# A change to a kernel

A Trainium2 kernel in Tile for eight cores. Each change is traced through the code before it is run; then its result is given, and at the end why.

## The inputs

From the reference program:

~~~python
kernel_name = 'mk_macaron_d1_jaxref_r8_4dd77e'
~~~

The reference program's inputs, by name, type and shape, before any split over the cores:

~~~text
L0_attn_x: bfloat16 [8, 512, 128]
L0_attn_w_q: bfloat16 [128, 128]
L0_attn_w_k: bfloat16 [128, 128]
L0_attn_w_v: bfloat16 [128, 128]
L0_attn_w_o: bfloat16 [128, 128]
L0_attn_rel_emb: bfloat16 [65, 8]
L0_ffn_Wg: bfloat16 [8, 128, 512]
L0_ffn_Wu: bfloat16 [8, 128, 512]
L0_ffn_Wd: bfloat16 [8, 512, 128]
~~~

## The kernel

This version passes the check below.

~~~python
import numpy as np
import ml_dtypes
import concourse.bass as bass
from concourse import mybir
ACT = mybir.ActivationFunctionType
ALU = mybir.AluOpType
BF = mybir.dt.bfloat16
F32 = mybir.dt.float32
L, C, H, D, E, F = 512, 128, 16, 8, 8, 512
NB = L // 128
def input_shard_spec():
    return {"L0_attn_x": (("core_a", "core_b", "hbm"), None, None)}
def _bf(a):
    return np.ascontiguousarray(a).astype(ml_dtypes.bfloat16)
def _consts():
    p = np.arange(128)
    ident = np.eye(128)
    inv = 1.0 / 10000.0 ** (np.arange(0, D, 2) / D)
    ang = np.arange(L)[None, :] * inv[(p % D) // 2][:, None]
    trig = np.stack([np.cos(ang), np.sin(ang)], 1).astype(np.float32)
    same_d = (p[:, None] % 8 == p[None, :] % 8) * 1.0
    mask16 = (p[:, None] // 8 == np.arange(16)[None, :]) * 1.0
    maskq4 = ((p[:, None] // 8) % 4 == np.arange(4)[None, :]) * 1.0
    hmask = (p[:, None] // 8 == np.arange(16)[None, :]) * 1.0
    sel = np.zeros((128, 4, 32))
    for c in range(4):
        for q in range(4):
            for d in range(8):
                sel[32 * c + 8 * q + d, c, d] = 1.0
    bsel = np.zeros((128, 128))
    for i in range(4):
        bsel[32 * i + 8, 32 * i:32 * i + 32] = 1.0
    a1 = np.zeros((128, 64))
    for j in range(32):
        a1[32 - j, j] += 1.0
        a1[0, j] -= 1.0
        a1[j + 1, 32 + j] += 1.0
        a1[0, 32 + j] -= 1.0
    cb = np.concatenate([ident, same_d, sel.reshape(128, 128), bsel, a1, mask16], 1)
    cf = np.concatenate([hmask, maskq4, mask16], 1)
    return _bf(cb), cf.astype(np.float32), trig.reshape(128, 2 * L)
def kernel(tc, ins, outs):
    nc = tc.nc
    PE, DVE, SC, GP = nc.tensor, nc.vector, nc.scalar, nc.gpsimd
    cb_np, cf_np, trig_np = _consts()
    cb_d = nc.inline_tensor(cb_np, name="cst_bf")
    cf_d = nc.inline_tensor(cf_np, name="cst_f32")
    trig_d = nc.inline_tensor(trig_np, name="cst_trig")
    x_d = ins["L0_attn_x"]
    out_d = outs[0]
    WR = 272
    d_r = nc.dram_tensor("scr_r", [128 * WR], BF)
    d_t = nc.dram_tensor("scr_t", [128 * 1280], BF)
    d_j = nc.dram_tensor("scr_j", [256], BF)
    with tc.sbuf_pool(name="cst", bufs=1) as cst, tc.sbuf_pool(name="wrk", bufs=1) as wrk:
        x0 = cst.tile([128, NB, C], BF, name="x0")
        nc.sync.dma_start(out=x0[:], in_=x_d[0].rearrange("(b p) c -> p b c", p=128))
        cb = cst.tile([128, cb_np.shape[1]], BF, name="cb")
        nc.scalar.dma_start(out=cb[:], in_=cb_d[:, :])
        ident, same_d = cb[:, 0:128], cb[:, 128:256]
        sel = cb[:, 256:384].rearrange("p (c r) -> p c r", c=4)
        bsel, a1 = cb[:, 384:512], cb[:, 512:576]
        wg, wu, wd = [], [], []
        for e in range(E):
            g = cst.tile([128, F], BF, name=f"wg{e}")
            u = cst.tile([128, F], BF, name=f"wu{e}")
            d = cst.tile([128, 4, C], BF, name=f"wd{e}")
            nc.sync.dma_start(out=g[:], in_=ins["L0_ffn_Wg"][e])
            nc.scalar.dma_start(out=u[:], in_=ins["L0_ffn_Wu"][e])
            nc.sync.dma_start(out=d[:], in_=ins["L0_ffn_Wd"][e].rearrange("(j p) c -> p j c", p=128))
            wg.append(g), wu.append(u), wd.append(d)
        cf = cst.tile([128, 36], F32, name="cf")
        nc.sync.dma_start(out=cf[:], in_=cf_d[:, :])
        hmask, maskq4, mask16 = cf[:, 0:16], cf[:, 16:20], cf[:, 20:36]
        trig = cst.tile([128, 2, L], F32, name="trig")
        nc.sync.dma_start(out=trig[:], in_=trig_d[:, :].rearrange("p (t l) -> p t l", t=2))
        wqkvo = cst.tile([128, 4, C], BF, name="wqkvo")
        for i, n in enumerate("qkvo"):
            nc.sync.dma_start(out=wqkvo[:, i, :], in_=ins[f"L0_attn_w_{n}"][:, :])
        rel = cst.tile([33, D], BF, name="rel")
        nc.sync.dma_start(out=rel[:], in_=ins["L0_attn_rel_emb"][0:33, :])
        rel0 = cst.tile([128, D], BF, name="rel0")
        nc.sync.dma_start(out=rel0[:], in_=ins["L0_attn_rel_emb"][0:1, :].to_broadcast([128, D]))
        wT = cst.tile([128, 5, C], BF, name="wT")
        wop = cst.tile([128, 4, C], BF, name="wop")
        rw = cst.tile([128, WR], BF, name="rw")
        tw = cst.tile([128, 1280], BF, name="tw")
        vs = cst.tile([128, NB, H, 32], BF, name="vs")
        def layernorm(xs, psum, tag, nm):
            st = wrk.tile([128, NB, 6], F32, name=f"st{nm}")
            mv = wrk.tile([128, NB, 2], F32, name=f"mv{nm}")
            rs = wrk.tile([128, NB], F32, name=f"rs{nm}")
            xh = wrk.tile([128, NB, C], BF, name=f"xh{nm}")
            xT = wrk.tile([128, L], BF, name=f"xT{nm}")
            tp = psum.tile([128, L], BF, name=f"tp{nm}", tag=tag)
            for b in range(NB):
                DVE.bn_stats(out=st[:, b], in_=xs[:, b])
                DVE.bn_aggr(out=mv[:, b], in_=st[:, b])
            DVE.tensor_scalar(rs[:], mv[:, :, 1], 1e-5, None, ALU.add)
            SC.activation(rs[:], rs[:], ACT.Ln)
            SC.activation(rs[:], rs[:], ACT.Exp, scale=-0.5)
            for b in range(NB):
                DVE.tensor_scalar(xh[:, b], xs[:, b], mv[:, b, 0:1], rs[:, b:b + 1], ALU.subtract, ALU.mult)
                PE.transpose(tp[:, b * 128:(b + 1) * 128], xh[:, b], ident)
            SC.copy(out=xT[:], in_=tp[:])
            return xT
        def ffn(xs, dst, nm):
            with tc.psum_pool(name=f"pf{nm}", bufs=3) as ps, tc.psum_pool(name=f"py{nm}", bufs=1) as py, tc.sbuf_pool(name=f"sf{nm}", bufs=3) as sf:
                xT = layernorm(xs, ps, "g", nm)
                y = py.tile([128, NB, C], F32, name="y")
                pend = None
                def down(e, j, h):
                    for b in range(NB):
                        first = e == 0 and j == 0 and b == 0
                        last = e == E - 1 and j == 3
                        PE.matmul(y[:, b], lhsT=h[:, b * 128:(b + 1) * 128], rhs=wd[e][:, j], start=first, stop=last, skip_group_check=True)
                for e in range(E):
                    for j in range(4):
                        pg = ps.tile([128, L], F32, name="pg", tag="g")
                        pu = ps.tile([128, L], F32, name="pu", tag="u")
                        PE.matmul(pg[:], lhsT=wg[e][:, j * 128:(j + 1) * 128], rhs=xT[:], start=True, stop=True)
                        PE.matmul(pu[:], lhsT=wu[e][:, j * 128:(j + 1) * 128], rhs=xT[:], start=True, stop=True)
                        s = sf.tile([128, L], BF, name="s")
                        h = sf.tile([128, L], BF, name="h")
                        SC.activation(s[:], pg[:], ACT.Silu)
                        DVE.tensor_tensor(h[:], pu[:], s[:], ALU.mult)
                        if pend:
                            down(*pend)
                        pend = (e, j, h)
                down(*pend)
                DVE.scalar_tensor_tensor(dst[:], y[:], 0.5, xs[:], ALU.mult, ALU.add)
        with tc.psum_pool(name="pprep", bufs=1) as pp:
            wps = pp.tile([128, 4, C], BF, name="wps")
            for i in range(3):
                PE.transpose(wps[:, i], wqkvo[:, i], ident)
            DVE.tensor_scalar(wT[:, 0], wps[:, 0], float(D) ** -0.5, None, ALU.mult)
            DVE.tensor_copy(wT[:, 2], wps[:, 1])
            DVE.tensor_copy(wT[:, 4], wps[:, 2])
            for k in (0, 2):
                src = wT[:, k].rearrange("p (a t) -> p a t", t=2)
                dst = wT[:, k + 1].rearrange("p (a t) -> p a t", t=2)
                DVE.tensor_scalar(dst[:, :, 0], src[:, :, 1], -1.0, None, ALU.mult)
                DVE.tensor_copy(dst[:, :, 1], src[:, :, 0])
            wopad = wrk.tile([128, H, 32], BF, name="wopad")
            GP.memset(wopad[:], 0.0)
            GP.tensor_copy(wopad[:, :, 0:D], wqkvo[:, 3].rearrange("p (h d) -> p h d", h=H))
            for g in range(4):
                PE.transpose(wps[:, g], wopad[:, 4 * g:4 * g + 4].rearrange("p a b -> p (a b)"), ident)
            DVE.tensor_copy(wop[:], wps[:])
            GP.memset(vs[:], 0.0)
            GP.memset(vs[:, :, :, D:D + 1], 1.0)
            zero = wrk.tile([128, 1280], BF, name="zero")
            GP.memset(zero[:], 0.0)
            nc.sync.dma_start(out=d_r[:].rearrange("(p f) -> p f", p=128), in_=zero[:, 0:WR])
            nc.sync.dma_start(out=d_t[:].rearrange("(p f) -> p f", p=128), in_=zero[:])
            relrep = wrk.tile([33, 16, D], BF, name="relrep")
            DVE.tensor_copy(relrep[:], rel[:].unsqueeze(1).to_broadcast([33, 16, D]))
            pr = pp.tile([128, 32], F32, name="pr")
            PE.matmul(pr[:], lhsT=relrep[:].rearrange("p a b -> p (a b)"), rhs=a1[0:33, 32:64], start=True, stop=True)
            xr = wrk.tile([128, 32], BF, name="xr")
            DVE.tensor_copy(xr[:], pr[:])
            pj = pp.tile([32, D], F32, name="pj")
            PE.matmul(pj[:], lhsT=a1[0:33, 0:32], rhs=rel[:], start=True, stop=True)
            xj = wrk.tile([32, D], BF, name="xj")
            DVE.tensor_copy(xj[:], pj[:])
            nc.sync.dma_start(out=bass.AP(d_r, 113, [[8 * WR + 1, 16], [WR, 8], [1, 32]]), in_=xr[:])
            nc.sync.dma_start(out=rw[:], in_=d_r[:].rearrange("(p f) -> p f", p=128))
            nc.sync.dma_start(out=d_j[:].rearrange("(j d) -> j d", d=D), in_=xj[:])
            nc.sync.dma_start(out=bass.AP(d_t, 0, [[1288, 128], [1, 256]]), in_=bass.AP(d_j, 0, [[0, 128], [1, 256]]))
            nc.sync.dma_start(out=tw[:], in_=d_t[:].rearrange("(p f) -> p f", p=128))
        x1 = cst.tile([128, NB, C], F32, name="x1")
        ffn(x0, x1, "a")
        x2 = cst.tile([128, NB, C], F32, name="x2")
        with tc.psum_pool(name="pbig", bufs=2) as pb, tc.psum_pool(name="psm", bufs=2) as ps, tc.sbuf_pool(name="sa", bufs=1) as sa, tc.sbuf_pool(name="sp", bufs=3) as sp:
            xT = layernorm(x1, ps, "ctx", "n")
            qk = []
            for k in (0, 2):
                pq = pb.tile([128, 2, L], F32, name="pq", tag="s")
                for t in range(2):
                    PE.matmul(pq[:, t], lhsT=wT[:, k + t], rhs=xT[:], start=True, stop=True)
                tt = sp.tile([128, 2, L], F32, name="tt")
                DVE.tensor_tensor(tt[:], pq[:], trig[:], ALU.mult)
                r = sa.tile([128, L], BF, name=f"rot{k}")
                GP.tensor_tensor(r[:], tt[:, 0], tt[:, 1], ALU.add)
                qk.append(r)
            qT, kT = qk
            pv = ps.tile([128, NB, H, D], F32, name="pv", tag="rb")
            for b in range(NB):
                PE.matmul(pv[:, b].rearrange("p h d -> p (h d)"), lhsT=xT[:, b * 128:(b + 1) * 128], rhs=wT[:, 4], start=True, stop=True)
            for b in range(NB):
                DVE.tensor_tensor(vs[:, b, :, 0:D], pv[:, b], rel0[:].unsqueeze(1).to_broadcast([128, H, D]), ALU.add)
            qbd = sa.tile([128, H, L], BF, name="qbd")
            qb16 = sa.tile([128, H, L], BF, name="qb16")
            for h in range(H):
                DVE.tensor_scalar(qbd[:, h], qT[:], hmask[:, h:h + 1], None, ALU.mult)
            for h in range(0, H, 2):
                pr = pb.tile([128, 2, L], F32, name="pr", tag="s")
                for t in range(2):
                    PE.matmul(pr[:, t], lhsT=same_d, rhs=qbd[:, h + t], start=True, stop=True)
                DVE.tensor_tensor(
                    qb16[:, h:h + 2].rearrange("p t (a q) -> p (t a) q", q=16),
                    pr[:].rearrange("p t (a q) -> p (t a) q", q=16),
                    mask16.unsqueeze(1).to_broadcast([128, 64, 16]),
                    ALU.mult,
                )
            for qb in range(NB):
                q0 = qb * 128
                ctx = ps.tile([128, 4, 128], F32, name="ctx", tag="ctx")
                rb = ps.tile([128, 8, H, 4], F32, name="rb", tag="rb")
                rstart = [True] * 4
                for kb in range(qb + 1):
                    pt = sp.tile([128, H, 128], BF, name="pt")
                    ms = range(8) if kb == qb else (range(2) if kb == qb - 1 else ())
                    for hh in range(2):
                        S = pb.tile([128, 8, 128], F32, name="S", tag="s")
                        for t in range(2):
                            g = 2 * hh + t
                            PE.matmul(S[:, 4 * t:4 * t + 4], lhsT=kT[:, kb * 128:kb * 128 + 128], rhs=qbd[:, 4 * g:4 * g + 4, q0:q0 + 128], start=True, stop=len(ms) == 0, skip_group_check=True)
                        for m in ms:
                            c0 = (144 if kb == qb else 16) - 16 * m
                            for t in range(2):
                                g = 2 * hh + t
                                PE.matmul(S[:, 4 * t:4 * t + 4, 16 * m:16 * m + 16], lhsT=rw[:, c0:c0 + 128], rhs=qb16[:, 4 * g:4 * g + 4, q0 + 16 * m:q0 + 16 * m + 16], start=False, stop=m == ms[-1], skip_group_check=True)
                        ph = pt[:, 8 * hh:8 * hh + 8]
                        SC.activation(ph, S[:], ACT.Exp)
                        if kb == qb:
                            GP.affine_select(ph, ph, [[0, 8], [1, 128]], ALU.is_ge, 0.0, base=0, channel_multiplier=-1)
                    for h in range(H):
                        g, i = h // 4, h % 4
                        PE.matmul(ctx[32 * i:32 * i + 32, g], lhsT=vs[:, kb, h], rhs=pt[:, h], start=kb == 0 and g == 0, stop=False, skip_group_check=True)
                    for m4 in range(len(ms) * 4):
                        b, c = m4 // 4, m4 % 4
                        t0 = (4 * m4 + (0 if kb == qb else 128)) * D
                        PE.matmul(rb[32 * c:32 * c + 32, b], lhsT=tw[:, t0:t0 + 32], rhs=pt[:, :, 4 * m4:4 * m4 + 4], start=rstart[c], stop=kb == qb, skip_group_check=True)
                        rstart[c] = False
                mm = sp.tile([128, 8, H, 4], BF, name="mm")
                DVE.tensor_tensor(mm[:].rearrange("p b h q -> p (b h) q"), rb[:].rearrange("p b h q -> p (b h) q"), maskq4.unsqueeze(1).to_broadcast([128, 128, 4]), ALU.mult)
                for c in range(4):
                    for i in range(4):
                        PE.matmul(
                            ctx[32 * i:32 * i + 32].rearrange("p g (b c q) -> p g b c q", b=8, c=4)[:, :, :, c, :],
                            lhsT=sel[:, c],
                            rhs=mm[:].rearrange("p b (g i) q -> p g i b q", i=4)[:, :, i],
                            start=False, stop=c == 3, skip_group_check=True,
                        )
                cs = sp.tile([128, 4, 128], BF, name="cs")
                SC.copy(out=cs[:], in_=ctx[:])
                lb = ps.tile([128, 4, 128], F32, name="lb", tag="rb")
                PE.matmul(lb[:], lhsT=bsel, rhs=cs[:], start=True, stop=True)
                rl = sp.tile([128, 4, 128], F32, name="rl")
                DVE.reciprocal(rl[:], lb[:])
                cn = sp.tile([128, 4, 128], BF, name="cn")
                DVE.tensor_tensor(cn[:], cs[:], rl[:], ALU.mult)
                ao = ps.tile([128, C], F32, name="ao", tag="ctx")
                for g in range(4):
                    PE.matmul(ao[:], lhsT=cn[:, g], rhs=wop[:, g], start=g == 0, stop=g == 3)
                DVE.tensor_tensor(x2[:, qb], ao[:], x1[:, qb], ALU.add)
        yo = cst.tile([128, NB * C], BF, name="yo")
        ffn(x2, yo[:].rearrange("p (b c) -> p b c", b=NB), "b")
        every = cst.tile([128, 8, NB * C], BF, name="every")
        with tc.collective(replica_groups=[list(range(8))], shared_outs=[every[:]], sems=1) as cc:
            (recv,) = cc.sems
            cc.remote_dma_broadcast_einops(every[:], yo[:], remote_sem=recv, repeat="R p f -> S p R f")
            cc.wait_inc(recv, 16, acquire=[every[:]])
        for r in range(8):
            eng = nc.sync if r % 2 == 0 else nc.scalar
            eng.dma_start(out=out_d[r].rearrange("(b p) c -> p b c", p=128), in_=every[:, r].rearrange("p (b c) -> p b c", b=NB))
~~~

## The check

Each version is built for the chip and then run in the instruction-level simulator with its race detector on. The run must end, and the outputs must be finite and agree with the reference within bounds. A version can fail by a data race, a semaphore race, a deadlock, NaN or inf, wrong values, a read of memory that it has not written, or a refusal by the build. The simulator fills memory that was never written with NaN and refuses most reads of bytes that still belong to an earlier tile. Tile gives a tile its slot at its first write; tiles of one tag take their slots in the order in which the code first writes them, while other ready work may be reordered; a deadlock over slots is found when the kernel is built.

## Change 1, to the kernel above

~~~diff
--- before.py
+++ after.py
@@ -6,27 +6,32 @@
 ALU = mybir.AluOpType
 BF = mybir.dt.bfloat16
 F32 = mybir.dt.float32
+I32 = mybir.dt.int32
 L, C, H, D, E, F = 512, 128, 16, 8, 8, 512
 NB = L // 128
+HL = L // 2
 def input_shard_spec():
     return {"L0_attn_x": (("core_a", "core_b", "hbm"), None, None)}
 def _bf(a):
     return np.ascontiguousarray(a).astype(ml_dtypes.bfloat16)
 def _consts():
     p = np.arange(128)
-    ident = np.eye(128)
+    d, j4, c4, h16 = p % 8, (p // 8) % 4, p // 32, p // 8
     inv = 1.0 / 10000.0 ** (np.arange(0, D, 2) / D)
-    ang = np.arange(L)[None, :] * inv[(p % D) // 2][:, None]
-    trig = np.stack([np.cos(ang), np.sin(ang)], 1).astype(np.float32)
-    same_d = (p[:, None] % 8 == p[None, :] % 8) * 1.0
-    mask16 = (p[:, None] // 8 == np.arange(16)[None, :]) * 1.0
-    maskq4 = ((p[:, None] // 8) % 4 == np.arange(4)[None, :]) * 1.0
-    hmask = (p[:, None] // 8 == np.arange(16)[None, :]) * 1.0
+    iv = inv[d // 2]
+    angk = np.arange(L)[None, :] * iv[:, None]
+    trigk = np.stack([np.cos(angk), np.sin(angk)], 1)
+    qc = np.arange(128)
+    pos = 16 * (qc // 4)[None, :] + 4 * c4[:, None] + (qc % 4)[None, :]
+    angq = pos * iv[:, None]
+    trigq = np.stack([np.cos(angq), np.sin(angq)], 1)
+    trig = np.concatenate([trigq.reshape(128, 256), trigk.reshape(128, 1024)], 1)
+    m4 = (j4[:, None] == np.arange(4)[None, :]) * 1.0
     sel = np.zeros((128, 4, 32))
     for c in range(4):
         for q in range(4):
-            for d in range(8):
-                sel[32 * c + 8 * q + d, c, d] = 1.0
+            for dd in range(8):
+                sel[32 * c + 8 * q + dd, c, dd] = 1.0
     bsel = np.zeros((128, 128))
     for i in range(4):
         bsel[32 * i + 8, 32 * i:32 * i + 32] = 1.0
@@ -36,13 +41,16 @@
         a1[0, j] -= 1.0
         a1[j + 1, 32 + j] += 1.0
         a1[0, 32 + j] -= 1.0
-    cb = np.concatenate([ident, same_d, sel.reshape(128, 128), bsel, a1, mask16], 1)
-    cf = np.concatenate([hmask, maskq4, mask16], 1)
-    return _bf(cb), cf.astype(np.float32), trig.reshape(128, 2 * L)
+    same_d = d[:, None] == d[None, :]
+    repk = np.stack([same_d & (h16[:, None] == (4 * g + j4)[None, :]) for g in range(4)], 1) * 1.0
+    repq = np.stack([same_d & (c4[:, None] == c4[None, :]) & (j4[:, None] == j) for j in range(4)], 1) * 1.0
+    cb = np.concatenate([sel.reshape(128, 128), bsel, a1, repk.reshape(128, 512), repq.reshape(128, 512)], 1)
+    return _bf(np.eye(128)), _bf(cb), m4.astype(np.float32), trig.astype(np.float32)
 def kernel(tc, ins, outs):
     nc = tc.nc
-    PE, DVE, SC, GP = nc.tensor, nc.vector, nc.scalar, nc.gpsimd
-    cb_np, cf_np, trig_np = _consts()
+    PE, DVE, SC, GP, SP = nc.tensor, nc.vector, nc.scalar, nc.gpsimd, nc.sync
+    id_np, cb_np, cf_np, trig_np = _consts()
+    id_d = nc.inline_tensor(id_np, name="cst_id")
     cb_d = nc.inline_tensor(cb_np, name="cst_bf")
     cf_d = nc.inline_tensor(cf_np, name="cst_f32")
     trig_d = nc.inline_tensor(trig_np, name="cst_trig")
@@ -52,215 +60,343 @@
     d_r = nc.dram_tensor("scr_r", [128 * WR], BF)
     d_t = nc.dram_tensor("scr_t", [128 * 1280], BF)
     d_j = nc.dram_tensor("scr_j", [256], BF)
-    with tc.sbuf_pool(name="cst", bufs=1) as cst, tc.sbuf_pool(name="wrk", bufs=1) as wrk:
+    with tc.sbuf_pool(name="cst", bufs=1) as cst, tc.sbuf_pool(name="wrk", bufs=1) as wrk, tc.sbuf_pool(name="rot", bufs=3) as rot, tc.psum_pool(name="ps", bufs=1) as ps:
         x0 = cst.tile([128, NB, C], BF, name="x0")
-        nc.sync.dma_start(out=x0[:], in_=x_d[0].rearrange("(b p) c -> p b c", p=128))
+        ident = cst.tile([128, 128], BF, name="ident")
+        wg = cst.tile([128, E, F], BF, name="wg")
+        wu = cst.tile([128, E, F], BF, name="wu")
+        wd = cst.tile([128, E, 4, C], BF, name="wd")
         cb = cst.tile([128, cb_np.shape[1]], BF, name="cb")
-        nc.scalar.dma_start(out=cb[:], in_=cb_d[:, :])
-        ident, same_d = cb[:, 0:128], cb[:, 128:256]
-        sel = cb[:, 256:384].rearrange("p (c r) -> p c r", c=4)
-        bsel, a1 = cb[:, 384:512], cb[:, 512:576]
-        wg, wu, wd = [], [], []
-        for e in range(E):
-            g = cst.tile([128, F], BF, name=f"wg{e}")
-            u = cst.tile([128, F], BF, name=f"wu{e}")
-            d = cst.tile([128, 4, C], BF, name=f"wd{e}")
-            nc.sync.dma_start(out=g[:], in_=ins["L0_ffn_Wg"][e])
-            nc.scalar.dma_start(out=u[:], in_=ins["L0_ffn_Wu"][e])
-            nc.sync.dma_start(out=d[:], in_=ins["L0_ffn_Wd"][e].rearrange("(j p) c -> p j c", p=128))
-            wg.append(g), wu.append(u), wd.append(d)
-        cf = cst.tile([128, 36], F32, name="cf")
-        nc.sync.dma_start(out=cf[:], in_=cf_d[:, :])
-        hmask, maskq4, mask16 = cf[:, 0:16], cf[:, 16:20], cf[:, 20:36]
-        trig = cst.tile([128, 2, L], F32, name="trig")
-        nc.sync.dma_start(out=trig[:], in_=trig_d[:, :].rearrange("p (t l) -> p t l", t=2))
+        m4 = cst.tile([128, 4], F32, name="m4")
+        trig = cst.tile([128, 1280], F32, name="trig")
         wqkvo = cst.tile([128, 4, C], BF, name="wqkvo")
-        for i, n in enumerate("qkvo"):
-            nc.sync.dma_start(out=wqkvo[:, i, :], in_=ins[f"L0_attn_w_{n}"][:, :])
         rel = cst.tile([33, D], BF, name="rel")
-        nc.sync.dma_start(out=rel[:], in_=ins["L0_attn_rel_emb"][0:33, :])
         rel0 = cst.tile([128, D], BF, name="rel0")
-        nc.sync.dma_start(out=rel0[:], in_=ins["L0_attn_rel_emb"][0:1, :].to_broadcast([128, D]))
+        zero = cst.tile([128, 1280], BF, name="zero")
+        GP.memset(zero[:], 0.0)
+        SP.dma_start(out=x0[:], in_=x_d[0].rearrange("(b p) c -> p b c", p=128))
+        SC.dma_start(out=ident[:], in_=id_d[:, :])
+        def ld(eng, t, nm, e0, e1):
+            if nm == "Wd":
+                eng.dma_start(out=t[:, e0:e1], in_=ins["L0_ffn_Wd"][e0:e1].rearrange("e (j p) c -> p e j c", p=128))
+            else:
+                eng.dma_start(out=t[:, e0:e1], in_=ins["L0_ffn_" + nm][e0:e1].rearrange("e p f -> p e f"))
+        ld(SP, wg, "Wg", 0, 1)
+        ld(SC, wu, "Wu", 0, 1)
+        ld(SP, wd, "Wd", 0, 1)
+        ld(SC, wu, "Wu", 1, 2)
+        for e0, e1 in ((1, 2), (2, 4), (4, 6), (6, 8)):
+            ld(SP, wg, "Wg", e0, e1)
+            if e0 > 1:
+                ld(SP, wu, "Wu", e0, e1)
+            ld(SP, wd, "Wd", e0, e1)
+            if e0 == 2:
+                SP.dma_start(out=rel[:], in_=ins["L0_attn_rel_emb"][0:33, :])
+                SP.dma_start(out=cb[:], in_=cb_d[:, :])
+                for i, n in enumerate("qkvo"):
+                    SP.dma_start(out=wqkvo[:, i, :], in_=ins[f"L0_attn_w_{n}"][:, :])
+        SP.dma_start(out=m4[:], in_=cf_d[:, :])
+        SP.dma_start(out=rel0[:], in_=ins["L0_attn_rel_emb"][0:1, :].to_broadcast([128, D]))
+        SP.dma_start(out=trig[:], in_=trig_d[:, :])
+        SP.dma_start(out=d_r[:].rearrange("(p f) -> p f", p=128), in_=zero[:, 0:WR])
+        SP.dma_start(out=d_t[:].rearrange("(p f) -> p f", p=128), in_=zero[:])
+        sel = cb[:, 0:128].rearrange("p (c r) -> p c r", c=4)
+        bsel, a1 = cb[:, 128:256], cb[:, 256:320]
+        repk = cb[:, 320:832].rearrange("p (g m) -> p g m", g=4)
+        repq = cb[:, 832:1344].rearrange("p (g m) -> p g m", g=4)
+        trigq = trig[:, 0:256].rearrange("p (t q) -> p t q", t=2)
+        trigk = trig[:, 256:1280].rearrange("p (t l) -> p t l", t=2)
         wT = cst.tile([128, 5, C], BF, name="wT")
         wop = cst.tile([128, 4, C], BF, name="wop")
         rw = cst.tile([128, WR], BF, name="rw")
         tw = cst.tile([128, 1280], BF, name="tw")
         vs = cst.tile([128, NB, H, 32], BF, name="vs")
-        def layernorm(xs, psum, tag, nm):
-            st = wrk.tile([128, NB, 6], F32, name=f"st{nm}")
-            mv = wrk.tile([128, NB, 2], F32, name=f"mv{nm}")
-            rs = wrk.tile([128, NB], F32, name=f"rs{nm}")
-            xh = wrk.tile([128, NB, C], BF, name=f"xh{nm}")
-            xT = wrk.tile([128, L], BF, name=f"xT{nm}")
-            tp = psum.tile([128, L], BF, name=f"tp{nm}", tag=tag)
-            for b in range(NB):
-                DVE.bn_stats(out=st[:, b], in_=xs[:, b])
+        warm = cst.tile([128, 8], F32, name="warm")
+        GP.memset(warm[:], 0.0)
+        SC.activation(warm[:], warm[:], ACT.Silu)
+        def s_tile(nm):
+            return ps.tile([128, 2, 512], F32, name=nm, tag="s", bufs=3)
+        def y_tile(nm, shape=(128, 512), dt=F32):
+            return ps.tile(list(shape), dt, name=nm, tag="y", bufs=2)
+        def layernorm(xs, b0, nm, xT, tp):
+            st = wrk.tile([128, 2, 6], F32, name=f"st{nm}")
+            mv = wrk.tile([128, 2, 2], F32, name=f"mv{nm}")
+            hv = wrk.tile([128, 2], F32, name=f"hv{nm}")
+            tt = wrk.tile([128, 2], F32, name=f"nt{nm}")
+            ri = wrk.tile([128, 2], I32, name=f"ri{nm}")
+            rs = ri[:].bitcast(F32)
+            xh = wrk.tile([128, 2, C], BF, name=f"xh{nm}")
+            for b in range(2):
+                DVE.bn_stats(out=st[:, b], in_=xs[:, b0 + b])
                 DVE.bn_aggr(out=mv[:, b], in_=st[:, b])
-            DVE.tensor_scalar(rs[:], mv[:, :, 1], 1e-5, None, ALU.add)
-            SC.activation(rs[:], rs[:], ACT.Ln)
-            SC.activation(rs[:], rs[:], ACT.Exp, scale=-0.5)
-            for b in range(NB):
-                DVE.tensor_scalar(xh[:, b], xs[:, b], mv[:, b, 0:1], rs[:, b:b + 1], ALU.subtract, ALU.mult)
-                PE.transpose(tp[:, b * 128:(b + 1) * 128], xh[:, b], ident)
-            SC.copy(out=xT[:], in_=tp[:])
-            return xT
-        def ffn(xs, dst, nm):
-            with tc.psum_pool(name=f"pf{nm}", bufs=3) as ps, tc.psum_pool(name=f"py{nm}", bufs=1) as py, tc.sbuf_pool(name=f"sf{nm}", bufs=3) as sf:
-                xT = layernorm(xs, ps, "g", nm)
-                y = py.tile([128, NB, C], F32, name="y")
-                pend = None
-                def down(e, j, h):
-                    for b in range(NB):
-                        first = e == 0 and j == 0 and b == 0
-                        last = e == E - 1 and j == 3
-                        PE.matmul(y[:, b], lhsT=h[:, b * 128:(b + 1) * 128], rhs=wd[e][:, j], start=first, stop=last, skip_group_check=True)
-                for e in range(E):
-                    for j in range(4):
-                        pg = ps.tile([128, L], F32, name="pg", tag="g")
-                        pu = ps.tile([128, L], F32, name="pu", tag="u")
-                        PE.matmul(pg[:], lhsT=wg[e][:, j * 128:(j + 1) * 128], rhs=xT[:], start=True, stop=True)
-                        PE.matmul(pu[:], lhsT=wu[e][:, j * 128:(j + 1) * 128], rhs=xT[:], start=True, stop=True)
-                        s = sf.tile([128, L], BF, name="s")
-                        h = sf.tile([128, L], BF, name="h")
-                        SC.activation(s[:], pg[:], ACT.Silu)
-                        DVE.tensor_tensor(h[:], pu[:], s[:], ALU.mult)
-                        if pend:
-                            down(*pend)
-                        pend = (e, j, h)
-                down(*pend)
-                DVE.scalar_tensor_tensor(dst[:], y[:], 0.5, xs[:], ALU.mult, ALU.add)
-        with tc.psum_pool(name="pprep", bufs=1) as pp:
-            wps = pp.tile([128, 4, C], BF, name="wps")
+            DVE.tensor_scalar(hv[:], mv[:, :, 1], 0.5, 0.5e-5, ALU.mult, ALU.add)
+            DVE.tensor_scalar(ri[:], hv[:].bitcast(I32), 1, None, ALU.logical_shift_right)
+            DVE.tensor_scalar(ri[:], ri[:], -1.0, float(0x5f3759df - (1 << 22)), ALU.mult, ALU.add)
+            for _ in range(2):
+                DVE.tensor_tensor(tt[:], rs, rs, ALU.mult)
+                DVE.tensor_tensor(tt[:], tt[:], hv[:], ALU.mult)
+                DVE.scalar_tensor_tensor(rs, tt[:], 1.5, rs, ALU.subtract, ALU.mult)
+            for b in range(2):
+                DVE.tensor_scalar(xh[:, b], xs[:, b0 + b], mv[:, b, 0:1], rs[:, b:b + 1], ALU.subtract, ALU.mult)
+                PE.transpose(tp[:, b * 128:(b + 1) * 128], xh[:, b], ident[:])
+            SC.copy(out=xT, in_=tp[:, 0:HL])
+        def ffn_stream(xT, y, nm):
+            pend = []
+            started = [False, False]
+            left = [E * 4 * 2] * 2
+            def down():
+                if not pend:
+                    return
+                h, e, js, hs = pend.pop()
+                for jj, j in enumerate(js):
+                    for hi, hf in enumerate(hs):
+                        for b in range(2):
+                            left[hf] -= 1
+                            col = (jj * len(hs) + hi) * HL + b * 128
+                            PE.matmul(y[hf][:, b * 128:(b + 1) * 128], lhsT=h[:, col:col + 128], rhs=wd[:, e, j], start=not started[hf], stop=left[hf] < 2, skip_group_check=True)
+                            started[hf] = True
+            def step(e, js, hs):
+                p = s_tile("p" + nm)
+                for w, t in ((wg, 0), (wu, 1)):
+                    for jj, j in enumerate(js):
+                        n = len(hs) * HL
+                        PE.matmul(p[:, t, jj * n:(jj + 1) * n], lhsT=w[:, e, j * 128:(j + 1) * 128], rhs=xT[:, hs[0] * HL:hs[0] * HL + n], start=jj == 0, stop=True, skip_group_check=True)
+                s = rot.tile([128, 512], BF, name="s" + nm, tag="fs")
+                h = rot.tile([128, 512], BF, name="h" + nm, tag="fh")
+                SC.activation(s[:], p[:, 0], ACT.Silu)
+                DVE.tensor_tensor(h[:], p[:, 1], s[:], ALU.mult)
+                down()
+                pend.append((h, e, js, hs))
+            return step, down
+        def prep_weights():
+            wps = ps.tile([128, 4, C], BF, name="wps", tag="s", bufs=3)
             for i in range(3):
-                PE.transpose(wps[:, i], wqkvo[:, i], ident)
+                PE.transpose(wps[:, i], wqkvo[:, i], ident[:])
             DVE.tensor_scalar(wT[:, 0], wps[:, 0], float(D) ** -0.5, None, ALU.mult)
             DVE.tensor_copy(wT[:, 2], wps[:, 1])
             DVE.tensor_copy(wT[:, 4], wps[:, 2])
+            yield
             for k in (0, 2):
                 src = wT[:, k].rearrange("p (a t) -> p a t", t=2)
                 dst = wT[:, k + 1].rearrange("p (a t) -> p a t", t=2)
-                DVE.tensor_scalar(dst[:, :, 0], src[:, :, 1], -1.0, None, ALU.mult)
-                DVE.tensor_copy(dst[:, :, 1], src[:, :, 0])
+                GP.tensor_scalar(dst[:, :, 0], src[:, :, 1], -1.0, None, ALU.mult)
+                GP.tensor_copy(dst[:, :, 1], src[:, :, 0])
             wopad = wrk.tile([128, H, 32], BF, name="wopad")
             GP.memset(wopad[:], 0.0)
             GP.tensor_copy(wopad[:, :, 0:D], wqkvo[:, 3].rearrange("p (h d) -> p h d", h=H))
-            for g in range(4):
-                PE.transpose(wps[:, g], wopad[:, 4 * g:4 * g + 4].rearrange("p a b -> p (a b)"), ident)
-            DVE.tensor_copy(wop[:], wps[:])
             GP.memset(vs[:], 0.0)
             GP.memset(vs[:, :, :, D:D + 1], 1.0)
-            zero = wrk.tile([128, 1280], BF, name="zero")
-            GP.memset(zero[:], 0.0)
-            nc.sync.dma_start(out=d_r[:].rearrange("(p f) -> p f", p=128), in_=zero[:, 0:WR])
-            nc.sync.dma_start(out=d_t[:].rearrange("(p f) -> p f", p=128), in_=zero[:])
+            yield
+            wps = ps.tile([128, 4, C], BF, name="wps2", tag="s", bufs=3)
+            for g in range(4):
+                PE.transpose(wps[:, g], wopad[:, 4 * g:4 * g + 4].rearrange("p a b -> p (a b)"), ident[:])
+            SC.copy(out=wop[:], in_=wps[:])
+            yield
             relrep = wrk.tile([33, 16, D], BF, name="relrep")
-            DVE.tensor_copy(relrep[:], rel[:].unsqueeze(1).to_broadcast([33, 16, D]))
-            pr = pp.tile([128, 32], F32, name="pr")
-            PE.matmul(pr[:], lhsT=relrep[:].rearrange("p a b -> p (a b)"), rhs=a1[0:33, 32:64], start=True, stop=True)
+            GP.tensor_copy(relrep[:], rel[:].unsqueeze(1).to_broadcast([33, 16, D]))
+            pr = s_tile("pr")
+            PE.matmul(pr[:, 0, 0:32], lhsT=relrep[:].rearrange("p a b -> p (a b)"), rhs=a1[0:33, 32:64], start=True, stop=True)
+            PE.matmul(pr[0:32, 1, 0:D], lhsT=a1[0:33, 0:32], rhs=rel[:], start=True, stop=True)
             xr = wrk.tile([128, 32], BF, name="xr")
-            DVE.tensor_copy(xr[:], pr[:])
-            pj = pp.tile([32, D], F32, name="pj")
-            PE.matmul(pj[:], lhsT=a1[0:33, 0:32], rhs=rel[:], start=True, stop=True)
+            DVE.tensor_copy(xr[:], pr[:, 0, 0:32])
             xj = wrk.tile([32, D], BF, name="xj")
-            DVE.tensor_copy(xj[:], pj[:])
-            nc.sync.dma_start(out=bass.AP(d_r, 113, [[8 * WR + 1, 16], [WR, 8], [1, 32]]), in_=xr[:])
-            nc.sync.dma_start(out=rw[:], in_=d_r[:].rearrange("(p f) -> p f", p=128))
-            nc.sync.dma_start(out=d_j[:].rearrange("(j d) -> j d", d=D), in_=xj[:])
-            nc.sync.dma_start(out=bass.AP(d_t, 0, [[1288, 128], [1, 256]]), in_=bass.AP(d_j, 0, [[0, 128], [1, 256]]))
-            nc.sync.dma_start(out=tw[:], in_=d_t[:].rearrange("(p f) -> p f", p=128))
+            DVE.tensor_copy(xj[:], pr[0:32, 1, 0:D])
+            SP.dma_start(out=d_j[:].rearrange("(j d) -> j d", d=D), in_=xj[:])
+            SP.dma_start(out=bass.AP(d_r, 113, [[8 * WR + 1, 16], [WR, 8], [1, 32]]), in_=xr[:])
+            SP.dma_start(out=bass.AP(d_t, 0, [[1288, 128], [1, 256]]), in_=bass.AP(d_j, 0, [[0, 128], [1, 256]]))
+            SP.dma_start(out=rw[:], in_=d_r[:].rearrange("(p f) -> p f", p=128))
+            SP.dma_start(out=tw[:], in_=d_t[:].rearrange("(p f) -> p f", p=128))
+            yield
+        qbd = [cst.tile([128, 4, 4, 64], BF, name=f"qbd{i}") for i in range(2)]
+        qb4 = [cst.tile([128, 4, 4, 64], BF, name=f"qb4{i}") for i in range(2)]
+        ktr = cst.tile([128, 4, L], BF, name="ktr")
         x1 = cst.tile([128, NB, C], F32, name="x1")
-        ffn(x0, x1, "a")
         x2 = cst.tile([128, NB, C], F32, name="x2")
-        with tc.psum_pool(name="pbig", bufs=2) as pb, tc.psum_pool(name="psm", bufs=2) as ps, tc.sbuf_pool(name="sa", bufs=1) as sa, tc.sbuf_pool(name="sp", bufs=3) as sp:
-            xT = layernorm(x1, ps, "ctx", "n")
-            qk = []
-            for k in (0, 2):
-                pq = pb.tile([128, 2, L], F32, name="pq", tag="s")
-                for t in range(2):
-                    PE.matmul(pq[:, t], lhsT=wT[:, k + t], rhs=xT[:], start=True, stop=True)
-                tt = sp.tile([128, 2, L], F32, name="tt")
-                DVE.tensor_tensor(tt[:], pq[:], trig[:], ALU.mult)
-                r = sa.tile([128, L], BF, name=f"rot{k}")
-                GP.tensor_tensor(r[:], tt[:, 0], tt[:, 1], ALU.add)
-                qk.append(r)
-            qT, kT = qk
-            pv = ps.tile([128, NB, H, D], F32, name="pv", tag="rb")
-            for b in range(NB):
-                PE.matmul(pv[:, b].rearrange("p h d -> p (h d)"), lhsT=xT[:, b * 128:(b + 1) * 128], rhs=wT[:, 4], start=True, stop=True)
-            for b in range(NB):
-                DVE.tensor_tensor(vs[:, b, :, 0:D], pv[:, b], rel0[:].unsqueeze(1).to_broadcast([128, H, D]), ALU.add)
-            qbd = sa.tile([128, H, L], BF, name="qbd")
-            qb16 = sa.tile([128, H, L], BF, name="qb16")
-            for h in range(H):
-                DVE.tensor_scalar(qbd[:, h], qT[:], hmask[:, h:h + 1], None, ALU.mult)
-            for h in range(0, H, 2):
-                pr = pb.tile([128, 2, L], F32, name="pr", tag="s")
-                for t in range(2):
-                    PE.matmul(pr[:, t], lhsT=same_d, rhs=qbd[:, h + t], start=True, stop=True)
-                DVE.tensor_tensor(
-                    qb16[:, h:h + 2].rearrange("p t (a q) -> p (t a) q", q=16),
-                    pr[:].rearrange("p t (a q) -> p (t a) q", q=16),
-                    mask16.unsqueeze(1).to_broadcast([128, 64, 16]),
-                    ALU.mult,
-                )
-            for qb in range(NB):
-                q0 = qb * 128
-                ctx = ps.tile([128, 4, 128], F32, name="ctx", tag="ctx")
-                rb = ps.tile([128, 8, H, 4], F32, name="rb", tag="rb")
-                rstart = [True] * 4
-                for kb in range(qb + 1):
-                    pt = sp.tile([128, H, 128], BF, name="pt")
-                    ms = range(8) if kb == qb else (range(2) if kb == qb - 1 else ())
-                    for hh in range(2):
-                        S = pb.tile([128, 8, 128], F32, name="S", tag="s")
-                        for t in range(2):
-                            g = 2 * hh + t
-                            PE.matmul(S[:, 4 * t:4 * t + 4], lhsT=kT[:, kb * 128:kb * 128 + 128], rhs=qbd[:, 4 * g:4 * g + 4, q0:q0 + 128], start=True, stop=len(ms) == 0, skip_group_check=True)
-                        for m in ms:
-                            c0 = (144 if kb == qb else 16) - 16 * m
-                            for t in range(2):
-                                g = 2 * hh + t
-                                PE.matmul(S[:, 4 * t:4 * t + 4, 16 * m:16 * m + 16], lhsT=rw[:, c0:c0 + 128], rhs=qb16[:, 4 * g:4 * g + 4, q0 + 16 * m:q0 + 16 * m + 16], start=False, stop=m == ms[-1], skip_group_check=True)
-                        ph = pt[:, 8 * hh:8 * hh + 8]
-                        SC.activation(ph, S[:], ACT.Exp)
-                        if kb == qb:
-                            GP.affine_select(ph, ph, [[0, 8], [1, 128]], ALU.is_ge, 0.0, base=0, channel_multiplier=-1)
-                    for h in range(H):
-                        g, i = h // 4, h % 4
-                        PE.matmul(ctx[32 * i:32 * i + 32, g], lhsT=vs[:, kb, h], rhs=pt[:, h], start=kb == 0 and g == 0, stop=False, skip_group_check=True)
-                    for m4 in range(len(ms) * 4):
-                        b, c = m4 // 4, m4 % 4
-                        t0 = (4 * m4 + (0 if kb == qb else 128)) * D
-                        PE.matmul(rb[32 * c:32 * c + 32, b], lhsT=tw[:, t0:t0 + 32], rhs=pt[:, :, 4 * m4:4 * m4 + 4], start=rstart[c], stop=kb == qb, skip_group_check=True)
-                        rstart[c] = False
-                mm = sp.tile([128, 8, H, 4], BF, name="mm")
-                DVE.tensor_tensor(mm[:].rearrange("p b h q -> p (b h) q"), rb[:].rearrange("p b h q -> p (b h) q"), maskq4.unsqueeze(1).to_broadcast([128, 128, 4]), ALU.mult)
+        xTa = [cst.tile([128, HL], BF, name=f"xTa{i}") for i in range(2)]
+        xTc = cst.tile([128, L], BF, name="xTc")
+        def prep_attn(hf):
+            t0 = hf * HL
+            tp = ps.tile([128, 512], BF, name="tpa", tag="s", bufs=3)
+            layernorm(x1, 2 * hf, f"n{hf}", xTa[hf][:], tp)
+            yield
+            xT = xTa[hf]
+            xc = xT[:].rearrange("p (n c q) -> p c n q", c=4, q=4)
+            pq = s_tile("pq")
+            for t in range(2):
+                PE.matmul(pq[:, 1, t * HL:(t + 1) * HL], lhsT=wT[:, 2 + t], rhs=xT[:], start=t == 0, stop=True, skip_group_check=True)
+            for t in range(2):
+                for g in range(4):
+                    for c in range(4):
+                        PE.matmul(pq[32 * c:32 * c + 32, 0, (t * 4 + g) * 64:(t * 4 + g + 1) * 64], lhsT=wT[:, t, 32 * g:32 * g + 32], rhs=xc[:, c], start=t == 0 and g == 0, stop=True, skip_group_check=True)
+            tk = rot.tile([128, 2, HL], F32, name="tk", tag="tk", bufs=2)
+            DVE.tensor_tensor(tk[:], pq[:, 1].rearrange("p (t l) -> p t l", t=2), trigk[:, :, t0:t0 + HL], ALU.mult)
+            kT = rot.tile([128, HL], BF, name="kT", tag="kT", bufs=2)
+            DVE.tensor_tensor(kT[:], tk[:, 0], tk[:, 1], ALU.add)
+            tq = rot.tile([128, 2, 4, 64], F32, name="tq", tag="tk", bufs=2)
+            for t in range(2):
+                DVE.tensor_tensor(tq[:, t], pq[:, 0, t * 256:(t + 1) * 256].rearrange("p (g q) -> p g q", g=4), trigq[:, t, hf * 64:hf * 64 + 64].unsqueeze(1).to_broadcast([128, 4, 64]), ALU.mult)
+            qc = rot.tile([128, 4, 64], BF, name="qc", tag="qc", bufs=2)
+            DVE.tensor_tensor(qc[:], tq[:, 0], tq[:, 1], ALU.add)
+            yield
+            for j in range(4):
+                DVE.tensor_scalar(qbd[hf][:, j], qc[:], m4[:, j:j + 1], None, ALU.mult)
+            pk = s_tile("pk")
+            for g in range(4):
+                PE.matmul(pk[:, g // 2, (g % 2) * HL:(g % 2 + 1) * HL], lhsT=repk[:, g], rhs=kT[:], start=g % 2 == 0, stop=True, skip_group_check=True)
+            SC.copy(out=ktr[:, :, t0:t0 + HL], in_=pk[:].rearrange("p a (g l) -> p (a g) l", g=2))
+            yield
+            pb = s_tile("pb")
+            for j in range(4):
+                PE.matmul(pb[:, j // 2, (j % 2) * 256:(j % 2 + 1) * 256], lhsT=repq[:, j], rhs=qc[:].rearrange("p g q -> p (g q)"), start=j % 2 == 0, stop=True, skip_group_check=True)
+            DVE.tensor_tensor(
+                qb4[hf][:].rearrange("p j g (n q) -> p (j g n) q", q=4),
+                pb[:].rearrange("p a (m q) -> p (a m) q", q=4),
+                m4[:].unsqueeze(1).to_broadcast([128, 256, 4]),
+                ALU.mult,
+            )
+            yield
+            pv = s_tile("pv")
+            for b in range(2):
+                PE.matmul(pv[:, 0, b * 128:(b + 1) * 128], lhsT=xT[:, b * 128:(b + 1) * 128], rhs=wT[:, 4], start=b == 0, stop=True, skip_group_check=True)
+            for b in range(2):
+                DVE.tensor_tensor(vs[:, 2 * hf + b, :, 0:D], pv[:, 0, b * 128:(b + 1) * 128].rearrange("p (h d) -> p h d", d=D), rel0[:].unsqueeze(1).to_broadcast([128, H, D]), ALU.add)
+            yield
+        def scores(qb, kb):
+            hf, w = qb // 2, (qb % 2) * 32
+            pt = rot.tile([128, 4, H, 32], BF, name="pt", tag="pt", bufs=4)
+            bs = range(8) if kb == qb else (range(2) if kb == qb - 1 else ())
+            for pr in range(2):
+                S = s_tile("S")
+                Sv = S[:].rearrange("p c (g j q) -> p c g j q", g=4, j=4)
+                for g in range(4):
+                    for ci in range(2):
+                        c = 2 * pr + ci
+                        r = slice(32 * c, 32 * c + 32)
+                        PE.matmul(Sv[:, ci, g], lhsT=ktr[r, g, kb * 128:kb * 128 + 128], rhs=qbd[hf][r, :, g, w:w + 32], start=g == 0, stop=g == 3 and not bs, skip_group_check=True)
+                for b in bs:
+                    c0 = (144 if kb == qb else 16) - 16 * b
+                    for ci in range(2):
+                        c = 2 * pr + ci
+                        r = slice(32 * c, 32 * c + 32)
+                        PE.matmul(Sv[:, ci, :, :, 4 * b:4 * b + 4], lhsT=rw[r, c0:c0 + 128], rhs=qb4[hf][r, :, :, w + 4 * b:w + 4 * b + 4].rearrange("p j g q -> p g j q"), start=False, stop=b == bs[-1], skip_group_check=True)
+                ph = pt[:, 2 * pr:2 * pr + 2].rearrange("p c h q -> p c (h q)")
+                SC.activation(ph, S[:], ACT.Exp)
+                if kb == qb:
+                    for ci in range(2):
+                        c = 2 * pr + ci
+                        GP.affine_select(pt[:, c].rearrange("p h (b q) -> p h b q", q=4), pt[:, c].rearrange("p h (b q) -> p h b q", q=4), [[0, 16], [16, 8], [1, 4]], ALU.is_ge, 0.0, base=4 * c, channel_multiplier=-1)
+            return pt, bs
+        class Query:
+            def __init__(self, qb):
+                self.qb = qb
+                self.ctx = y_tile("ctx", (128, 4, 128))
+                self.rb = y_tile("rb", (128, 8, H, 4))
+                self.rstart = [True] * 4
+            def accumulate(self, kb, pt, bs):
+                qb, ctx, rb = self.qb, self.ctx, self.rb
+                for g in range(4):
+                    for i in range(4):
+                        h = 4 * g + i
+                        PE.matmul(ctx[32 * i:32 * i + 32, g].rearrange("p (c q) -> p c q", c=4), lhsT=vs[:, kb, h], rhs=pt[:, :, h], start=kb == 0 and g == 0, stop=False, skip_group_check=True)
+                for m in range(len(bs) * 4):
+                    b, c = m // 4, m % 4
+                    t0 = (4 * m + (0 if kb == qb else 128)) * D
+                    PE.matmul(rb[32 * c:32 * c + 32, b], lhsT=tw[:, t0:t0 + 32], rhs=pt[:, c, :, 4 * b:4 * b + 4], start=self.rstart[c], stop=kb == qb, skip_group_check=True)
+                    self.rstart[c] = False
+            def finish(self):
+                qb, ctx, rb = self.qb, self.ctx, self.rb
+                mm = rot.tile([128, 8, H, 4], BF, name="mm", tag="mm", bufs=2)
+                DVE.tensor_tensor(mm[:].rearrange("p b h q -> p (b h) q"), rb[:].rearrange("p b h q -> p (b h) q"), m4[:].unsqueeze(1).to_broadcast([128, 128, 4]), ALU.mult)
                 for c in range(4):
                     for i in range(4):
                         PE.matmul(
-                            ctx[32 * i:32 * i + 32].rearrange("p g (b c q) -> p g b c q", b=8, c=4)[:, :, :, c, :],
+                            ctx[32 * i:32 * i + 32, :, 32 * c:32 * c + 32].rearrange("p g (b q) -> p g b q", q=4),
                             lhsT=sel[:, c],
-                            rhs=mm[:].rearrange("p b (g i) q -> p g i b q", i=4)[:, :, i],
+                            rhs=mm[:].rearrange("p b (g i) q -> p i g b q", i=4)[:, i],
                             start=False, stop=c == 3, skip_group_check=True,
                         )
-                cs = sp.tile([128, 4, 128], BF, name="cs")
-                SC.copy(out=cs[:], in_=ctx[:])
-                lb = ps.tile([128, 4, 128], F32, name="lb", tag="rb")
-                PE.matmul(lb[:], lhsT=bsel, rhs=cs[:], start=True, stop=True)
-                rl = sp.tile([128, 4, 128], F32, name="rl")
-                DVE.reciprocal(rl[:], lb[:])
-                cn = sp.tile([128, 4, 128], BF, name="cn")
-                DVE.tensor_tensor(cn[:], cs[:], rl[:], ALU.mult)
-                ao = ps.tile([128, C], F32, name="ao", tag="ctx")
+                cs = rot.tile([128, 512], BF, name="cs", tag="cs", bufs=2)
+                DVE.tensor_copy(cs[:], ctx[:].rearrange("p g q -> p (g q)"))
+                la = s_tile("la")
+                PE.matmul(la[:, 0], lhsT=bsel, rhs=cs[:], start=True, stop=True)
+                rl = rot.tile([128, 512], F32, name="rl", tag="rl", bufs=2)
+                DVE.reciprocal(rl[:], la[:, 0])
+                cn = rot.tile([128, 4, 128], BF, name="cn", tag="cn", bufs=2)
+                DVE.tensor_tensor(cn[:].rearrange("p g q -> p (g q)"), cs[:], rl[:], ALU.mult)
                 for g in range(4):
-                    PE.matmul(ao[:], lhsT=cn[:, g], rhs=wop[:, g], start=g == 0, stop=g == 3)
-                DVE.tensor_tensor(x2[:, qb], ao[:], x1[:, qb], ALU.add)
-        yo = cst.tile([128, NB * C], BF, name="yo")
-        ffn(x2, yo[:].rearrange("p (b c) -> p b c", b=NB), "b")
+                    PE.matmul(la[:, 1, 0:C], lhsT=cn[:, g].rearrange("p (c b q) -> p b c q", c=4, q=4), rhs=wop[:, g], start=g == 0, stop=g == 3)
+                DVE.tensor_tensor(x2[:, qb], la[:, 1, 0:C], x1[:, qb], ALU.add)
+        def run(gen, n=1):
+            for _ in range(n):
+                next(gen, None)
+        with tc.manual_schedule(engines={mybir.EngineType.Activation}):
+            xT1 = cst.tile([128, L], BF, name="xT1")
+            for hf in range(2):
+                tp = ps.tile([128, 512], BF, name="tp1", tag="s", bufs=3)
+                layernorm(x0, 2 * hf, f"a{hf}", xT1[:, hf * HL:(hf + 1) * HL], tp)
+            y = [y_tile(f"y1{hf}") for hf in range(2)]
+            step, flush = ffn_stream(xT1, y, "a")
+            pw = prep_weights()
+            for e in range(4):
+                for j in range(4):
+                    step(e, [j], [0, 1])
+                    if e >= 2:
+                        run(pw)
+            def evict(hf, dst, src):
+                DVE.scalar_tensor_tensor(dst[:, 2 * hf:2 * hf + 2].rearrange("p b c -> p (b c)"), y[hf][:, 0:HL], 0.5, src[:, 2 * hf:2 * hf + 2].rearrange("p b c -> p (b c)"), ALU.mult, ALU.add)
+            for e in range(4, 8):
+                for j in range(0, 4, 2):
+                    step(e, [j, j + 1], [0])
+            pa = [prep_attn(0), prep_attn(1)]
+            first = True
+            for e in range(4, 8):
+                for j in range(0, 4, 2):
+                    step(e, [j, j + 1], [1])
+                    if first:
+                        evict(0, x1, x0)
+                        first = False
+                    else:
+                        run(pa[0])
+            flush()
+            evict(1, x1, x0)
+            run(pa[0], 9)
+            units = [(qb, kb) for qb in range(NB) for kb in range(qb + 1)]
+            pend, qs = None, {}
+            def consume(p):
+                (qb, kb), pt, bs = p
+                if kb == 0:
+                    qs[qb] = Query(qb)
+                qs[qb].accumulate(kb, pt, bs)
+                if kb == qb:
+                    qs[qb].finish()
+                    if qb == 1:
+                        tp = ps.tile([128, 512], BF, name="tpc", tag="s", bufs=3)
+                        layernorm(x2, 0, "c0", xTc[:, 0:HL], tp)
+            for n, (qb, kb) in enumerate(units):
+                r = scores(qb, kb)
+                if pend:
+                    consume(pend)
+                pend = ((qb, kb),) + r
+                if n < 3:
+                    run(pa[1], 2)
+            consume(pend)
+            tp = ps.tile([128, 512], BF, name="tpc", tag="s", bufs=3)
+            layernorm(x2, 2, "c1", xTc[:, HL:L], tp)
+            yo = cst.tile([128, NB, C], BF, name="yo")
+            y = [y_tile(f"y2{hf}") for hf in range(2)]
+            step, flush = ffn_stream(xTc, y, "b")
+            for hf in range(2):
+                for e in range(8):
+                    for j in range(0, 4, 2):
+                        step(e, [j, j + 1], [hf])
+                        if hf == 1 and e == 0 and j == 0:
+                            evict(0, yo, x2)
+            flush()
+            evict(1, yo, x2)
         every = cst.tile([128, 8, NB * C], BF, name="every")
         with tc.collective(replica_groups=[list(range(8))], shared_outs=[every[:]], sems=1) as cc:
             (recv,) = cc.sems
-            cc.remote_dma_broadcast_einops(every[:], yo[:], remote_sem=recv, repeat="R p f -> S p R f")
+            cc.remote_dma_broadcast_einops(every[:], yo[:].rearrange("p b c -> p (b c)"), remote_sem=recv, repeat="R p f -> S p R f")
             cc.wait_inc(recv, 16, acquire=[every[:]])
         for r in range(8):
             eng = nc.sync if r % 2 == 0 else nc.scalar
~~~

### Trace

1. The diff, hunk by hunk.
 - Constants: `ident` gets its own tensor. `cb` becomes `sel`, `bsel`, `a1`, `repk`, `repq` (128+128+64+512+512 = 1344 columns). The f32 mask is `m4` [128,4]; `trig` is [128,1280].
 - Pools: one PSUM pool. Tag "s" is [128,2,512] F32 with `bufs=3`; tag "y" is one bank with `bufs=2`. SBUF pools are `cst`, `wrk` and `rot`.
 - Loads: weights are batched over experts, and `zero` is made at the start.
 - `layernorm`: works on two blocks, with rsqrt by an integer seed and Newton steps on DVE.
 - `ffn_stream`, and generators `prep_weights` and `prep_attn`.
 - `scores` and `Query`: attention on 32-row tiles, with queries permuted as (c, b, q).
 - Activation is placed under `tc.manual_schedule`.
 - The broadcast source is `yo` flattened.

2. PSUM space. Tag "s" takes 3 × 4 KiB = 6 banks, "y" takes 2 banks; 8 of 8. `wps` and `tp*` are smaller tiles in "s". It fits exactly.

3. Loads. Does each expert of each weight have a writer? Wg: 0, then 1, 2-3, 4-5, 6-7. Wd: the same. Wu: 0 and 1 on SC, then `if e0 > 1` gives 2-7 on SP. All are covered. `cb`, `rel` and `wqkvo` load at `e0 == 2`, `m4`, `rel0` and `trig` after the loop, all earlier in code than their readers. The zero DMAs of `d_r` and `d_t` come before the writes of `xr` and of the `d_j` copies in code, on the same DRAM tensors as before. The last element of the `d_t` pattern is 127·1288+255 = 163831, under 163840.

4. `layernorm`. `hv` = 0.5·var + 0.5e-5, half of v. Its bits are those of v less 1<<23, so the shift gives (i>>1) − (1<<22). Subtracting from `0x5f3759df - (1 << 22)` restores 0x5f3759df − (i>>1). The Trainium skill says VectorE arithmetic is fp32, exact only below 2^24; at 1.6e9 the rounding is about 64 to 128 units in a 2^23 mantissa, harmless to a seed. The Newton line `(tt - 1.5) * rs` flips the sign. Does a negative rsqrt remain? `range(2)` flips twice, and `tt` uses rs², so the result is positive, with error near 5e-6.

5. FFN counts. `left` = 8·4·2 = 64 per half, and each (e, j) issues 2 per half, so `left[hf] < 2` marks the last two. With `js=[j], hs=[0,1]`, h columns are (hi)·256+b·128; with two j and one half, (jj)·256+b·128. Both match how `p` was written. In `p`, `start=jj == 0` clears the bank's bits and the jj=1 columns overwrite where bits are clear. `y[hf]` has one bank per half and one start. Is `evict(0, x1, x0)` early? The first hf=1 `step` calls `down()`, which drains the last hf=0 item before the eviction. It is complete. `evict` reads the name `y` when called: y1 before the reassignment, y2 after.

6. Generators. `prep_weights` has 4 yields and 8 runs. `prep_attn` has 5 yields; `pa[0]` gets 7 + 9 runs. `pa[1]` gets 2 runs at n = 0, 1, 2, six in all, finished before unit n=3, (2,0), the first that needs `qbd[1]`. Half 1 of `ktr` and `vs` is first read at kb=2, later still.

7. Query layout. `xc[:, c]` holds positions 16n+4c+q. Output row 32c+8j+d, column block (t·4+g)·64, is feature 32g+8j+d, that is head 4g+j. `pos` in `trigq` is 16·(qc//4)+4·c4+qc%4, and half 1 starts at column 64, n=16. They agree. In bank 0 `start=t == 0 and g == 0` occurs once per quadrant c; zero regions are per bank × quadrant, so all 32 groups survive. Bank 1 holds the two K products, with one start.

8. Keys and bias queries. `repk[p,g,m]` picks head 4g+j4[m] with equal d, so `ktr` row 32c+8j+d is head 4g+j in each quadrant. `repq[:, j]` keeps the quadrant and copies row j to all four j'; `m4` then keeps q == j'. `rw` row 8i+d with i = 4c+j' matches query 16b+4c+j'. The bias is the same sum as before, split into four K=32 pieces.

9. `scores`. Trip qb=0, kb=0: pr=0 uses c=0 into bank 0 of S and c=1 into bank 1; pr=1 uses c=2 and c=3 in another slot. The Trainium skill warns that different row tiles must not write one bank at the same time. Here `Sv[:, ci, ...]` ties one row tile to one bank, in both the key and bias loops, and slot reuse waits on Exp. No collision. Row starts 0/32/64/96 are on the listed set. `affine_select` tests 4c + 16b + q − k ≥ 0, the causal condition. S is (g j q) = (h q), as `ph` expects.

10. `Query`. `ctx` columns are (c, b, q). For each quadrant i the start comes at g=0, kb=0; the remaining g overwrite clear bits. `rb` receives `pt[:, c, :, 4b:4b+4]` at m = 4b+c, query 16b+4c. Trip qb=2: kb=0 has no bias, kb=1 writes b=0,1 with `rstart`, kb=2 writes all eight b. Every element of `rb` is written before `mm`. `tw` reaches (28+128)·8+32 = 1280, its width. `finish` writes ctx [32,4,8,4] from mm as (g b q); the shapes agree.

11. Output projection. `lhsT=cn[:, g].rearrange("p (c b q) -> p b c q", ...)` is a stationary operand with three free dims, 8·4·4 = 128, in the order 16b+4c+q, which restores the true rows. Is that legal? The skill describes operands as start address plus step/num pairs in a 4-D layout, and partitions come from dim 0, which holds. Whether the builder accepts it for weights, fast weight load included, the Trainium skill does not say for this multi-dim form; some doubt remains. `la[:, 1]` is another bank than `la[:, 0]`.

12. Slots and deadlock. In code order each "s" tile ends its uses before three later ones are needed: `p`, S, `la` and the prep tiles are all consumed by nearby lines. "y": y1 pair, then ctx/rb after both evictions, then each Query after the previous `finish`, then the y2 pair. `pt` has 4 slots and at most two are live. `h` pends one of three. `tk` and `tq` share two. Activation in code order adds only backward edges, so no cycle is visible.

13. Engine legality. GP operands (`wT`, `relrep`, `wopad`, `pt`) are all SBUF. Each DVE instruction has at most one PSUM tensor input. DVE operands start at partition 0. PSUM writes come from PE only; the 2-byte transposes are contiguous with even counts.

14. NaN. `vs` is zeroed, column D set to one, then columns 0:D are written, so rows 9..31 of each ctx quadrant are zeros. Row 32i+8 is the sum of exps, positive through the diagonal, so `reciprocal` is finite.

15. Weighing. No certain fault was found. The riskiest new access is the row-tiled write into S, closed by `Sv[:, ci, g]` giving each row tile its own bank. The residual doubt is build refusal, over the 4-D stationary operand or the int32 seed arithmetic. The forecast is a pass.

Verdict before the run: it passes the check (chance of passing: 76 in 100).

### Result

The version was refused by the build.

~~~text
AssertionError: matmul: the stationary operand (lhsT) lowers to [[512, 128], [4, 8], [32, 4], [1, 4]], which must be a [K, M] pattern with exactly one free dimension (got 4 dims including the partition dim); slice or rearrange lhsT so its free dims merge (the compiler back end: "RHS AP can only have one free dimension")
~~~

## Why change 1 failed

Another version passed the same check. Against the failing version:

~~~diff
--- before.py
+++ after.py
@@ -297,7 +297,7 @@
                 for g in range(4):
                     for i in range(4):
                         h = 4 * g + i
-                        PE.matmul(ctx[32 * i:32 * i + 32, g].rearrange("p (c q) -> p c q", c=4), lhsT=vs[:, kb, h], rhs=pt[:, :, h], start=kb == 0 and g == 0, stop=False, skip_group_check=True)
+                        PE.matmul(ctx[32 * i:32 * i + 32, g].rearrange("p (b c q) -> p c b q", c=4, q=4), lhsT=vs[:, kb, h], rhs=pt[:, :, h].rearrange("p c (b q) -> p c b q", q=4), start=kb == 0 and g == 0, stop=False, skip_group_check=True)
                 for m in range(len(bs) * 4):
                     b, c = m // 4, m % 4
                     t0 = (4 * m + (0 if kb == qb else 128)) * D
@@ -310,7 +310,7 @@
                 for c in range(4):
                     for i in range(4):
                         PE.matmul(
-                            ctx[32 * i:32 * i + 32, :, 32 * c:32 * c + 32].rearrange("p g (b q) -> p g b q", q=4),
+                            ctx[32 * i:32 * i + 32].rearrange("p g (b c q) -> p g b c q", c=4, q=4)[:, :, :, c, :],
                             lhsT=sel[:, c],
                             rhs=mm[:].rearrange("p b (g i) q -> p i g b q", i=4)[:, i],
                             start=False, stop=c == 3, skip_group_check=True,
@@ -324,7 +324,7 @@
                 cn = rot.tile([128, 4, 128], BF, name="cn", tag="cn", bufs=2)
                 DVE.tensor_tensor(cn[:].rearrange("p g q -> p (g q)"), cs[:], rl[:], ALU.mult)
                 for g in range(4):
-                    PE.matmul(la[:, 1, 0:C], lhsT=cn[:, g].rearrange("p (c b q) -> p b c q", c=4, q=4), rhs=wop[:, g], start=g == 0, stop=g == 3)
+                    PE.matmul(la[:, 1, 0:C], lhsT=cn[:, g], rhs=wop[:, g], start=g == 0, stop=g == 3)
                 DVE.tensor_tensor(x2[:, qb], la[:, 1, 0:C], x1[:, qb], ALU.add)
         def run(gen, n=1):
             for _ in range(n):
~~~

The refused line is `PE.matmul(la[:, 1, 0:C], lhsT=cn[:, g].rearrange("p (c b q) -> p b c q", c=4, q=4), rhs=wop[:, g], ...)`. Change 1 keeps the context columns in (c, b, q) order and restores row order 16b+4c+q in the stationary operand. On `cn`, [128, 4, 128], a partition row is 512 elements. One g gives 128 contiguous columns with strides c: 32, b: 4, q: 1, so the permuted pattern is [4, 8], [32, 4], [1, 4]. That is exactly the pattern in the message. No neighbouring pair merges: 4 is not 4·32, and 32 is not 4·1. Three free dimensions remain where the builder demands one.

The deciding rule, one free dimension for `lhsT`, comes from the message. The skill pages print no such rule; they give a 4-D layout for operands in general.

The three hunks together cure it: the third makes `lhsT` plain, and the first two keep the values right. The permutation moves to the matmuls' outputs and moving operand: `ctx` is written as `"p (b c q) -> p c b q"`, with `pt` read in matching order, and the `sel` matmul writes `[:, :, :, c, :]`. The `ctx` columns then hold true query order, so plain `cn[:, g]` is right and has one free dimension.

On a chip. The build refuses this version, so no program exists and nothing reaches a chip.

The trace in hindsight. Step 11 reached the exact operand and asked "Is that legal?", then left "some doubt remains" and step 15 forecast a pass. It cited the general 4-D operand layout, admitted that this did not settle the case for weights, and still let the operand stand. The printed code offered a contrast: every `lhsT` in the passing kernel merges to one free dimension, `relrep` being flattened explicitly with `"p a b -> p (a b)"` (as is `wopad` for its transposes), and its multi-dimensional permutations stand only on `rhs` and on outputs. The strides 4, 32, 1 could have been written down on paper, showing that nothing merges. The TensorE page also describes the weights of a fast weight load by a single column step.

Step 15's second doubt, the int32 seed arithmetic, stands unchanged in the version that passed, so it was no fault for this check. Step 12's claim about "s" tiles was argued loosely, but the passing version keeps the same slots.

To carry over. When a change permutes columns inside the `lhsT` of a matmul without `perf_mode=DoubleRow`, write out its strides and merge them: more than one remaining free dimension is refused by this build, so the permutation belongs elsewhere, for example in the output or moving operand.
